# A change to a kernel

A Trainium2 kernel in raw Bass. Each change is traced through the code before it is run; then its result is given, and at the end why.

## The inputs

From the reference program:

~~~python
kernel_name = 'mk_rec_standalone_d1_rec_r8_06926e'
_drawn_inputs = setup_inputs
def setup_inputs(seed: int=0):
    np.random.seed(seed)
    _w = jnp.asarray
    def _rec_inputs():
        import jax
        import jax.numpy as jnp
        _rk = jax.random.key(seed)
        r_inputs = -0.000292821 + 1.00034 * jax.random.normal(jax.random.fold_in(_rk, 1), (1024, 32, 64), jnp.float32)
        return r_inputs
    r_inputs = _rec_inputs()
    def _L0_rec_setup():
        import jax, jax.numpy as jnp
        import numpy as np
        B, F_SIZE, DIM = (256, 32, 64)
        LAYER_SIZES = (128, 128)
        def _cin_forward(inputs, Ws, bs):
            batch, _, dim = inputs.shape
            x0 = inputs
            h = inputs
            finals = []
            n_layers = len(Ws)
            for i in range(n_layers):
                H = h.shape[1]
                M = x0.shape[1]
                z = jnp.einsum('bhd,bmd->bhmd', h, x0).reshape(batch, H * M, dim)
                out = jnp.einsum('bcd,oc->bod', z, Ws[i]) + bs[i][None, :, None]
                out = jax.nn.relu(out)
                size = Ws[i].shape[0]
                if i != n_layers - 1:
                    h = out[:, :size // 2, :]
                    finals.append(out[:, size // 2:, :])
                else:
                    finals.append(out)
            result = jnp.concatenate(finals, axis=1)
            return jnp.sum(result, axis=-1)
        key = jax.random.key(seed)
        k1, k2, k3 = jax.random.split(key, 3)
        inputs = jax.random.normal(k1, (B, F_SIZE, DIM), dtype=jnp.float32)
        W0 = jax.random.normal(k2, (128, F_SIZE * F_SIZE), dtype=jnp.float32) * 0.03
        b0 = jnp.zeros((128,), dtype=jnp.float32)
        W1 = jax.random.normal(k3, (128, 64 * F_SIZE), dtype=jnp.float32) * 0.03
        b1 = jnp.zeros((128,), dtype=jnp.float32)
        return {'inputs': inputs, 'W0': W0, 'b0': b0, 'W1': W1, 'b1': b1}
    _L0_rec_all = _L0_rec_setup()
    _L0_rec_in = {k: v for k, v in _L0_rec_all.items() if k in ('W0', 'b0', 'W1', 'b1')}
    del _L0_rec_all
    return {'r_inputs': r_inputs, 'L0_rec_W0': _L0_rec_in['W0'], 'L0_rec_b0': _L0_rec_in['b0'], 'L0_rec_W1': _L0_rec_in['W1'], 'L0_rec_b1': _L0_rec_in['b1']}
def setup_inputs(seed=0):
    import zlib
    import numpy as np
    out = dict(_drawn_inputs(seed))
    spreads = {'L0_rec_b0': (0.0, 0.1), 'L0_rec_b1': (0.0, 0.1)}
    factors = {}
    for name, (base, spread) in spreads.items():
        noise = np.random.default_rng([zlib.crc32(name.encode()), seed]).standard_normal(out[name].shape)
        drawn = base * np.exp(spread * noise) if base else spread * noise
        out[name] = jnp.asarray(drawn.astype(out[name].dtype))
    for name, factor in factors.items():
        out[name] = (out[name] * factor).astype(out[name].dtype)
    return out
~~~

## The kernel

This version passes the check below.

~~~python
from contextlib import ExitStack
import concourse.bass as bass
from concourse import mybir
F32 = mybir.dt.float32
F32R = mybir.dt.float32r
ALU = mybir.AluOpType
ACT = mybir.ActivationFunctionType
AX_X = mybir.AxisListType.X
P = 128
N = 512
DIM = 64
BPC = N // DIM
BODY = 4
RING = 4
GPC = 5
LOADS = 5
def past(count, n):
    return not isinstance(count, int) or count >= n
def build(nc, xT, w0, w0swap, w1, wuv, sel, b0, b1, outT):
    S = xT.shape[1]
    CHUNKS = S // N
    BATCH = S // DIM
    assert CHUNKS % BODY == 0 and (BODY * GPC) % RING == 0
    with ExitStack() as ctx:
        def sb(name, shape, dt=F32):
            return ctx.enter_context(nc.sbuf_tensor(name, shape, dt))
        def sem(name):
            return ctx.enter_context(nc.semaphore(name))
        q = sb("q", [P, BODY, 4, N])
        a = sb("a", [P, BODY, N])
        uv = sb("uv", [P, BODY, 2, N])
        z = sb("z", [P, RING, 4, N])
        zuv = sb("zuv", [P, 2, N])
        w0_sb = sb("w0_sb", [P, 4, P])
        w0s_sb = sb("w0s_sb", [P, 4, P])
        w1_sb = sb("w1_sb", [P, 16, P])
        wuv_sb = sb("wuv_sb", [P, P])
        sel_sb = sb("sel_sb", [P, 4, P])
        selr = sb("selr", [P, 4, P], F32R)
        b0_sb = sb("b0_sb", [P, 1])
        b1_sb = sb("b1_sb", [P, 1])
        r0 = sb("r0", [P, 2, N])
        hs = sb("hs", [P, 2, N], F32R)
        r1 = sb("r1", [P, 2, N])
        sum0 = sb("sum0", [P, BATCH])
        sum1 = sb("sum1", [P, BATCH])
        p_ps = ctx.enter_context(nc.psum_tensor("p_ps", [P, 4, N], F32))
        out0 = ctx.enter_context(nc.psum_tensor("out0", [P, 2, N], F32))
        out1 = ctx.enter_context(nc.psum_tensor("out1", [P, 2, N], F32))
        weights_loaded = sem("weights_loaded")
        x_loaded = [sem(f"x_loaded{s}") for s in range(BODY)]
        w_ready = sem("w_ready")
        sel_ready = sem("sel_ready")
        z_ready = sem("z_ready")
        zuv_ready = sem("zuv_ready")
        group_done = sem("group_done")
        layer0_done = sem("layer0_done")
        r0_ready = sem("r0_ready")
        hh_ready = sem("hh_ready")
        hl_ready = sem("hl_ready")
        p_ready = sem("p_ready")
        r1_ready = sem("r1_ready")
        sum0_ready = sem("sum0_ready")
        sum1_ready = sem("sum1_ready")
        stored = sem("stored")
        block = ctx.enter_context(nc.Block())
        def x_rows(pattern, row, c):
            return bass.AP(xT.tensor, row * S + c * N, [[st * S, n] for st, n in pattern] + [[1, N]])
        def run(eng, chunk):
            for c in range(BODY):
                chunk(c, c)
            with eng.Fori(BODY, CHUNKS - BODY, BODY) as base:
                for k in range(BODY):
                    chunk(base + k, k)
            for k in range(BODY):
                chunk(CHUNKS - BODY + k, k)
        def group1(c, j):
            return c * GPC + 2 + j - (isinstance(c, int) and c == CHUNKS - 1)
        def slot1(c, k, j):
            return (k * GPC + 2 + j - (isinstance(c, int) and c == CHUNKS - 1)) % RING
        def visit(c):
            return c // BODY + 1
        @block.sync
        def _(sp):
            def load(c, k):
                if past(c, BODY):
                    sp.wait_ge(z_ready, (c - BODY) * GPC + 6)
                sp.dma_start(q[:, k], x_rows([(0, 16), (4, 8), (1, 4)], 0, c)).then_inc(x_loaded[k], 16)
                sp.dma_start(a[0:96, k], x_rows([(4, 3), (1, 4), (4, 8)], 4, c)).then_inc(x_loaded[k], 16)
                sp.dma_start(a[96:128, k], x_rows([(1, 4), (4, 8)], 44, c)).then_inc(x_loaded[k], 16)
                sp.dma_start(uv[:, k, 0], x_rows([(0, 8), (1, 16)], 0, c)).then_inc(x_loaded[k], 16)
                sp.dma_start(uv[:, k, 1], x_rows([(0, 2), (1, 64)], 76, c)).then_inc(x_loaded[k], 16)
            run(sp, load)
            sp.wait_ge(sum0_ready, CHUNKS)
            sp.wait_ge(sum1_ready, CHUNKS)
            sp.dma_start(outT[0:64, :], sum0[64:128, :]).then_inc(stored, 16)
            sp.dma_start(outT[64:192, :], sum1[:, :]).then_inc(stored, 16)
            sp.wait_ge(stored, 32)
        @block.scalar
        def _(act):
            for dst, src in ((w0_sb, w0), (w0s_sb, w0swap), (w1_sb, w1), (wuv_sb, wuv), (sel_sb, sel), (b0_sb, b0), (b1_sb, b1)):
                act.dma_start(dst[:], src).then_inc(weights_loaded, 16)
            act.wait_ge(weights_loaded, 7 * 16)
            nc.scalar.activation(selr[:], sel_sb[:], ACT.Copy).then_inc(sel_ready, 1)
            def relu0(c, k):
                act.wait_ge(layer0_done, c + 1)
                if past(c, 2):
                    act.wait_ge(sum0_ready, c - 1)
                    act.wait_ge(hl_ready, c - 1)
                    act.wait_ge(p_ready, c - 1)
                nc.scalar.activation(r0[:, k % 2], out0[:, k % 2], ACT.Relu, bias=b0_sb[:]).then_inc(r0_ready, 1)
                nc.scalar.activation(hs[0:64, k % 2], out0[0:64, k % 2], ACT.Relu, bias=b0_sb[0:64]).then_inc(hh_ready, 1)
            def relu1(c, k):
                act.wait_ge(group_done, group1(c, 3) + 1)
                if past(c, 2):
                    act.wait_ge(sum1_ready, c - 1)
                nc.scalar.activation(r1[:, k % 2], out1[:, k % 2], ACT.Relu, bias=b1_sb[:]).then_inc(r1_ready, 1)
            relu0(0, 0)
            def chunk(c, k):
                if past(c, 1):
                    relu1(c - 1, (k - 1) % BODY)
                if not (isinstance(c, int) and c + 1 >= CHUNKS):
                    relu0(c + 1, (k + 1) % BODY)
            run(act, chunk)
            relu1(CHUNKS - 1, BODY - 1)
        @block.vector
        def _(dve):
            dve.wait_ge(weights_loaded, 7 * 16)
            nc.vector.tensor_tensor(w0_sb[:], w0_sb[:], w0s_sb[:], ALU.add).then_inc(w_ready, 1)
            def products0(c, k, g, slot):
                dve.wait_ge(x_loaded[k], 16 * LOADS * visit(c))
                if past(g, RING):
                    dve.wait_ge(group_done, g - RING + 1)
                nc.vector.tensor_tensor(z[:, slot], a[:, k].unsqueeze(1).to_broadcast([P, 4, N]), q[:, k], ALU.mult).then_inc(z_ready, 1)
                if past(c, 2):
                    dve.wait_ge(layer0_done, c - 1)
                nc.vector.tensor_tensor(zuv[:, k % 2], uv[:, k, 0], uv[:, k, 1], ALU.mult).then_inc(zuv_ready, 1)
            def products1(c, k, j, g, slot):
                if j == 0:
                    dve.wait_ge(p_ready, c + 1)
                if past(g, RING):
                    dve.wait_ge(group_done, g - RING + 1)
                nc.vector.tensor_tensor(z[:, slot], p_ps[:], q[:, k, j].unsqueeze(1).to_broadcast([P, 4, N]), ALU.mult).then_inc(z_ready, 1)
            def low_h(c, k):
                dve.wait_ge(r0_ready, c + 1)
                dve.wait_ge(hh_ready, c + 1)
                nc.vector.tensor_tensor(hs[64:128, k % 2], r0[0:64, k % 2], hs[0:64, k % 2].bitcast(F32), ALU.subtract).then_inc(hl_ready, 1)
            def sums0(c, k):
                nc.vector.tensor_reduce(sum0[64:128, bass.ds(c * BPC, BPC)], r0[64:128, k % 2].rearrange("p (b d) -> p b d", d=DIM), AX_X, ALU.add).then_inc(sum0_ready, 1)
            def sums1(c, k):
                dve.wait_ge(r1_ready, c + 1)
                nc.vector.tensor_reduce(sum1[:, bass.ds(c * BPC, BPC)], r1[:, k % 2].rearrange("p (b d) -> p b d", d=DIM), AX_X, ALU.add).then_inc(sum1_ready, 1)
            products0(0, 0, 0, 0)
            products0(1, 1, 1, 1)
            low_h(0, 0)
            sums0(0, 0)
            def chunk(c, k):
                for j in range(4):
                    products1(c, k, j, group1(c, j), slot1(c, k, j))
                    if j == 2 and not (isinstance(c, int) and c + 1 >= CHUNKS):
                        low_h(c + 1, (k + 1) % BODY)
                if not (isinstance(c, int) and c + 1 >= CHUNKS):
                    sums0(c + 1, (k + 1) % BODY)
                if past(c, 1):
                    sums1(c - 1, (k - 1) % BODY)
                if not (isinstance(c, int) and c + 2 >= CHUNKS):
                    products0(c + 2, (k + 2) % BODY, c * GPC + 6, (k * GPC + 6) % RING)
            run(dve, chunk)
            sums1(CHUNKS - 1, BODY - 1)
        @block.tensor
        def _(pe):
            pe.wait_ge(w_ready, 1)
            pe.wait_ge(sel_ready, 1)
            def contract0(c, k, g, slot):
                if past(c, 2):
                    pe.wait_ge(r0_ready, c - 1)
                    pe.wait_ge(hh_ready, c - 1)
                pe.wait_ge(z_ready, g + 1)
                for j in range(4):
                    last = nc.tensor.matmul(out0[:, k % 2], w0_sb[:, j], z[:, slot, j], start=j == 0, stop=False)
                last.then_inc(group_done, 1)
                pe.wait_ge(zuv_ready, c + 1)
                nc.tensor.matmul(out0[:, k % 2], wuv_sb[0:64], zuv[0:64, k % 2], start=False, stop=True).then_inc(layer0_done, 1)
            def contract1(c, k, j, g, slot):
                if j == 0 and past(c, 2):
                    pe.wait_ge(r1_ready, c - 1)
                pe.wait_ge(z_ready, g + 1)
                for i in range(4):
                    last = nc.tensor.matmul(out1[:, k % 2], w1_sb[:, 4 * j + i], z[:, slot, i], start=j + i == 0, stop=j + i == 6)
                last.then_inc(group_done, 1)
            def select(c, k):
                pe.wait_ge(hl_ready, c + 1)
                pe.wait_ge(hh_ready, c + 1)
                if past(c, 1):
                    pe.wait_ge(z_ready, c * GPC + 1)
                for i in range(4):
                    last = nc.tensor.matmul(p_ps[:, i], selr[:, i], hs[:, k % 2], start=True, stop=True)
                last.then_inc(p_ready, 1)
            contract0(0, 0, 0, 0)
            contract0(1, 1, 1, 1)
            select(0, 0)
            def chunk(c, k):
                for j in range(4):
                    contract1(c, k, j, group1(c, j), slot1(c, k, j))
                    if j == 1 and not (isinstance(c, int) and c + 1 >= CHUNKS):
                        select(c + 1, (k + 1) % BODY)
                if not (isinstance(c, int) and c + 2 >= CHUNKS):
                    contract0(c + 2, (k + 2) % BODY, c * GPC + 6, (k * GPC + 6) % RING)
            run(pe, chunk)
def kernel(r_inputs, L0_rec_W0, L0_rec_b0, L0_rec_W1, L0_rec_b1):
    import numpy as np
    import concourse.bacc as bacc
    from concourse.bass_utils import run_bass_kernel_spmd
    x = np.asarray(r_inputs)
    B, M, D = x.shape
    xT = np.ascontiguousarray(np.transpose(x, (1, 0, 2))).reshape(M, B * D)
    f = np.arange(16)
    xT = np.concatenate([xT, xT[0:12], xT[16:32], xT[16:32]] + [xT[4 * (f // 4) + e] for e in range(4)], axis=0)
    s, i, mb = (t.reshape(-1) for t in np.meshgrid(np.arange(4), np.arange(4), np.arange(8), indexing="ij"))
    block = np.where(s < 3, (mb + s + 1) % 8, 4 + mb % 4)
    fa = 4 * block + i
    w0t = np.ascontiguousarray(np.asarray(L0_rec_W0).T)
    w0t = np.concatenate([w0t, np.zeros((1, 128), w0t.dtype)], axis=0)
    fq = 4 * mb[:, None] + np.arange(4)[None, :]
    w0 = w0t[fa[:, None] * 32 + fq]
    w0swap = w0t[np.where((block != mb)[:, None], fq * 32 + fa[:, None], 1024)]
    wuv = np.concatenate([w0t[f * 32 + 4 * (f // 4) + e] for e in range(4)], axis=0)
    wuv = np.concatenate([wuv, wuv], axis=0)
    w1 = np.asarray(L0_rec_W1).reshape(128, 16, 4, 8, 4).transpose(1, 3, 4, 2, 0).reshape(128, 16, 128)
    sel = np.zeros((128, 4, 128), np.float32)
    r = np.arange(128)
    for ii in range(4):
        sel[4 * (r // 8) + ii, ii, r] = 1
        sel[64 + 4 * (r // 8) + ii, ii, r] = 1
    arrays = {"xT": xT, "w0": w0, "w0swap": w0swap, "w1": w1, "wuv": wuv, "sel": sel,
              "b0": np.asarray(L0_rec_b0).reshape(128, 1), "b1": np.asarray(L0_rec_b1).reshape(128, 1)}
    arrays = {n: np.ascontiguousarray(v) for n, v in arrays.items()}
    nc = bacc.Bacc("TRN2", target_bir_lowering=False, num_devices=1)
    args = [nc.dram_tensor(n, v.shape, mybir.dt.from_np(v.dtype), kind="ExternalInput").ap() for n, v in arrays.items()]
    outT = nc.dram_tensor("outT", (192, B), F32, kind="ExternalOutput").ap()
    build(nc, *args, outT)
    res = run_bass_kernel_spmd(nc, [arrays], core_ids=[0])
    return np.ascontiguousarray(res.results[0]["outT"].T)
~~~

## The check

Each version is built for the chip and then run in the instruction-level simulator with its race detector on. The run must end, and the outputs must be finite and agree with the reference within bounds. A version can fail by a data race, a semaphore race, a deadlock, NaN or inf, wrong values, a read of memory that it has not written, or a refusal by the build. The simulator fills memory that was never written with NaN and refuses most reads of bytes that still belong to an earlier tile.

## Change 1, to the kernel above

~~~diff
--- before.py
+++ after.py
@@ -13,10 +13,18 @@
 BODY = 4
 RING = 4
 GPC = 5
-LOADS = 5
+LOADS = 7
+BY_POOL = (3, 3, 2, 3, 2)
+BY_DVE = (0, 0, 0, 0, 2)
+SPLIT = tuple(p + d for p, d in zip(BY_POOL, BY_DVE))
+NATIVE1 = [4 * j + n for j in range(4) for n in range(SPLIT[j], 4)]
+PAIRS = 40
+COPY1, COPY2, COPY3 = [(0, 0, 40)], [(40, 0, 24), (104, 24, 16)], [(64, 0, 40)]
+UVP = 3 * PAIRS
+ROW_BLOCKS, ROW_OPPOSITE, ROW_PAIRS = 4, 44, 76
 def past(count, n):
     return not isinstance(count, int) or count >= n
-def build(nc, xT, w0, w0swap, w1, wuv, sel, b0, b1, outT):
+def build(nc, xT, w0, w0swap, w1, sel, takes, b0, b1, outT):
     S = xT.shape[1]
     CHUNKS = S // N
     BATCH = S // DIM
@@ -24,35 +32,56 @@
     with ExitStack() as ctx:
         def sb(name, shape, dt=F32):
             return ctx.enter_context(nc.sbuf_tensor(name, shape, dt))
+        def ps(name, shape):
+            return ctx.enter_context(nc.psum_tensor(name, shape, F32))
         def sem(name):
             return ctx.enter_context(nc.semaphore(name))
         q = sb("q", [P, BODY, 4, N])
-        a = sb("a", [P, BODY, N])
-        uv = sb("uv", [P, BODY, 2, N])
+        auv = sb("auv", [P, 2, 3, N])
         z = sb("z", [P, RING, 4, N])
-        zuv = sb("zuv", [P, 2, N])
-        w0_sb = sb("w0_sb", [P, 4, P])
-        w0s_sb = sb("w0s_sb", [P, 4, P])
-        w1_sb = sb("w1_sb", [P, 16, P])
-        wuv_sb = sb("wuv_sb", [P, P])
-        sel_sb = sb("sel_sb", [P, 4, P])
+        zh = sb("zh", [P, RING, 4, N], F32R)
+        zl = sb("zl", [P, RING, 4, N], F32R)
+        zuv = sb("zuv", [P, N], F32R)
+        staged_w1 = z[:, RING - 2].rearrange("p s n -> p (s n)").rearrange("p (s o) -> p s o", o=P)
+        staged = z[:, RING - 1].rearrange("p s n -> p (s n)").rearrange("p (s o) -> p s o", o=P)
+        staged_w0, staged_w0swap, staged_sel = staged[:, 0:5], staged[:, 5:10], staged[:, 10:14]
+        w0f = sb("w0f", [P, 5, P])
+        w0h = sb("w0h", [P, 5, P], F32R)
+        w0l = sb("w0l", [P, 5, P], F32R)
+        wuv_low = sb("wuv_low", [P, P])
+        wuv = sb("wuv", [P, P], F32R)
+        w1f = sb("w1f", [P, max(1, len(NATIVE1)), P])
+        w1h = sb("w1h", [P, 16, P], F32R)
+        w1l = sb("w1l", [P, 16, P], F32R)
         selr = sb("selr", [P, 4, P], F32R)
+        takes_sb = sb("takes_sb", [P, 2])
         b0_sb = sb("b0_sb", [P, 1])
         b1_sb = sb("b1_sb", [P, 1])
-        r0 = sb("r0", [P, 2, N])
         hs = sb("hs", [P, 2, N], F32R)
-        r1 = sb("r1", [P, 2, N])
+        r1 = sb("r1", [P, N])
         sum0 = sb("sum0", [P, BATCH])
         sum1 = sb("sum1", [P, BATCH])
-        p_ps = ctx.enter_context(nc.psum_tensor("p_ps", [P, 4, N], F32))
-        out0 = ctx.enter_context(nc.psum_tensor("out0", [P, 2, N], F32))
-        out1 = ctx.enter_context(nc.psum_tensor("out1", [P, 2, N], F32))
-        weights_loaded = sem("weights_loaded")
+        p_ps = ps("p_ps", [P, 4, N])
+        au_ps = ps("au_ps", [P, 2, N])
+        out0 = ps("out0", [P, N])
+        out1 = ps("out1", [P, N])
+        w0_loaded = sem("w0_loaded")
+        w1_loaded = sem("w1_loaded")
         x_loaded = [sem(f"x_loaded{s}") for s in range(BODY)]
-        w_ready = sem("w_ready")
-        sel_ready = sem("sel_ready")
+        w0f_ready = sem("w0f_ready")
+        w0h_ready = sem("w0h_ready")
+        w0l_ready = sem("w0l_ready")
+        selr_ready = sem("selr_ready")
+        w1h_ready = sem("w1h_ready")
+        w1l_ready = sem("w1l_ready")
+        au_ready = sem("au_ready")
         z_ready = sem("z_ready")
-        zuv_ready = sem("zuv_ready")
+        zh_ready = sem("zh_ready")
+        zl_pool_ready = sem("zl_pool_ready")
+        zl_dve_ready = sem("zl_dve_ready")
+        uv_ready = sem("uv_ready")
+        uvh_ready = sem("uvh_ready")
+        uvl_ready = sem("uvl_ready")
         group_done = sem("group_done")
         layer0_done = sem("layer0_done")
         r0_ready = sem("r0_ready")
@@ -64,32 +93,48 @@
         sum1_ready = sem("sum1_ready")
         stored = sem("stored")
         block = ctx.enter_context(nc.Block())
-        def x_rows(pattern, row, c):
-            return bass.AP(xT.tensor, row * S + c * N, [[st * S, n] for st, n in pattern] + [[1, N]])
+        def is_last(c, n=1):
+            return isinstance(c, int) and c >= CHUNKS - n
+        def group1(c, j):
+            return c * GPC + 2 + j - is_last(c)
+        def slot1(c, k, j):
+            return (k * GPC + 2 + j - is_last(c)) % RING
+        def group0(c):
+            return c if isinstance(c, int) and c < 2 else (c - 2) * GPC + 6
+        def slot0(c, k):
+            return c % RING if isinstance(c, int) and c < 2 else ((k - 2) % BODY * GPC + 6) % RING
+        def among1(c, j, slabs):
+            has = [n > 0 for n in slabs]
+            return 2 * has[4] + c * sum(has) + sum(has[:j + 1]) - (has[4] and is_last(c))
+        def among0(c, slabs):
+            has = [n > 0 for n in slabs]
+            return (c + 1) * has[4] if isinstance(c, int) and c < 2 else 2 * has[4] + (c - 1) * sum(has)
         def run(eng, chunk):
-            for c in range(BODY):
-                chunk(c, c)
+            for k in range(BODY):
+                chunk(k, k)
             with eng.Fori(BODY, CHUNKS - BODY, BODY) as base:
                 for k in range(BODY):
                     chunk(base + k, k)
             for k in range(BODY):
                 chunk(CHUNKS - BODY + k, k)
-        def group1(c, j):
-            return c * GPC + 2 + j - (isinstance(c, int) and c == CHUNKS - 1)
-        def slot1(c, k, j):
-            return (k * GPC + 2 + j - (isinstance(c, int) and c == CHUNKS - 1)) % RING
-        def visit(c):
-            return c // BODY + 1
+        def next_(k, n=1):
+            return (k + n) % BODY
+        def x_rows(pattern, row, c):
+            return bass.AP(xT.tensor, row * S + c * N, [[step * S, n] for step, n in pattern] + [[1, N]])
         @block.sync
         def _(sp):
             def load(c, k):
                 if past(c, BODY):
                     sp.wait_ge(z_ready, (c - BODY) * GPC + 6)
                 sp.dma_start(q[:, k], x_rows([(0, 16), (4, 8), (1, 4)], 0, c)).then_inc(x_loaded[k], 16)
-                sp.dma_start(a[0:96, k], x_rows([(4, 3), (1, 4), (4, 8)], 4, c)).then_inc(x_loaded[k], 16)
-                sp.dma_start(a[96:128, k], x_rows([(1, 4), (4, 8)], 44, c)).then_inc(x_loaded[k], 16)
-                sp.dma_start(uv[:, k, 0], x_rows([(0, 8), (1, 16)], 0, c)).then_inc(x_loaded[k], 16)
-                sp.dma_start(uv[:, k, 1], x_rows([(0, 2), (1, 64)], 76, c)).then_inc(x_loaded[k], 16)
+                if past(c, 2):
+                    sp.wait_ge(au_ready, c - 1)
+                    sp.wait_ge(uv_ready, c - 1)
+                sp.dma_start(auv[0:96, k % 2, 0], x_rows([(4, 3), (1, 4), (4, 8)], ROW_BLOCKS, c)).then_inc(x_loaded[k], 16)
+                sp.dma_start(auv[96:128, k % 2, 0], x_rows([(1, 4), (4, 8)], ROW_OPPOSITE, c)).then_inc(x_loaded[k], 16)
+                for first, pair, n in COPY1 + COPY2 + COPY3:
+                    sp.dma_start(auv[first:first + n, k % 2, 1:3],
+                                 x_rows([(1, n), (PAIRS, 2)], ROW_PAIRS + pair, c)).then_inc(x_loaded[k], 16)
             run(sp, load)
             sp.wait_ge(sum0_ready, CHUNKS)
             sp.wait_ge(sum1_ready, CHUNKS)
@@ -98,114 +143,219 @@
             sp.wait_ge(stored, 32)
         @block.scalar
         def _(act):
-            for dst, src in ((w0_sb, w0), (w0s_sb, w0swap), (w1_sb, w1), (wuv_sb, wuv), (sel_sb, sel), (b0_sb, b0), (b1_sb, b1)):
-                act.dma_start(dst[:], src).then_inc(weights_loaded, 16)
-            act.wait_ge(weights_loaded, 7 * 16)
-            nc.scalar.activation(selr[:], sel_sb[:], ACT.Copy).then_inc(sel_ready, 1)
-            def relu0(c, k):
+            for dst, src in ((staged_w0, w0), (staged_w0swap, w0swap), (takes_sb[:], takes), (b0_sb[:], b0)):
+                act.dma_start(dst, src).then_inc(w0_loaded, 16)
+            for dst, src in [(staged_sel, sel), (staged_w1, w1), (b1_sb[:], b1)] + [(w1f[:, n], w1[:, slab]) for n, slab in enumerate(NATIVE1)]:
+                act.dma_start(dst, src).then_inc(w1_loaded, 16)
+            def fetch(c, k):
+                act.wait_ge(x_loaded[k], 16 * LOADS * (c // BODY + 1))
+                if past(c, 1):
+                    act.wait_ge(z_ready, group0(c - 1) + 1)
+                    act.wait_ge(uvl_ready, c)
+                nc.scalar.activation(au_ps[:], auv[:, k % 2, 0:2], ACT.Copy).then_inc(au_ready, 1)
+            def high(j, group, slot):
+                if SPLIT[j]:
+                    act.wait_ge(z_ready, group + 1)
+                    nc.scalar.activation(zh[:, slot, 0:SPLIT[j]], z[:, slot, 0:SPLIT[j]], ACT.Copy).then_inc(zh_ready, 1)
+            def high_uv(c):
+                act.wait_ge(uv_ready, c + 1)
+                if past(c, 1):
+                    act.wait_ge(layer0_done, c)
+                nc.scalar.activation(zuv[0:UVP], au_ps[0:UVP, 1], ACT.Copy).then_inc(uvh_ready, 1)
+            def relu_h(c, k):
                 act.wait_ge(layer0_done, c + 1)
+                nc.scalar.activation(out0[0:64], out0[0:64], ACT.Relu, bias=b0_sb[0:64]).then_inc(r0_ready, 1)
                 if past(c, 2):
-                    act.wait_ge(sum0_ready, c - 1)
-                    act.wait_ge(hl_ready, c - 1)
                     act.wait_ge(p_ready, c - 1)
-                nc.scalar.activation(r0[:, k % 2], out0[:, k % 2], ACT.Relu, bias=b0_sb[:]).then_inc(r0_ready, 1)
-                nc.scalar.activation(hs[0:64, k % 2], out0[0:64, k % 2], ACT.Relu, bias=b0_sb[0:64]).then_inc(hh_ready, 1)
-            def relu1(c, k):
+                act.wait_ge(r0_ready, c + 1)
+                nc.scalar.activation(hs[0:64, k % 2], out0[0:64], ACT.Copy).then_inc(hh_ready, 1)
+            def sums0(c):
+                for b in range(BPC):
+                    row = out0[64:128, b * DIM:(b + 1) * DIM]
+                    last = nc.scalar.activation(row, row, ACT.Relu, bias=b0_sb[64:128],
+                                                accum_out=sum0[64:128, bass.ds(c * BPC + b, 1)])
+                last.then_inc(sum0_ready, 1)
+            def relu1(c):
                 act.wait_ge(group_done, group1(c, 3) + 1)
-                if past(c, 2):
-                    act.wait_ge(sum1_ready, c - 1)
-                nc.scalar.activation(r1[:, k % 2], out1[:, k % 2], ACT.Relu, bias=b1_sb[:]).then_inc(r1_ready, 1)
-            relu0(0, 0)
+                if past(c, 1):
+                    act.wait_ge(sum1_ready, c)
+                nc.scalar.activation(r1[:], out1[:], ACT.Relu, bias=b1_sb[:]).then_inc(r1_ready, 1)
+            fetch(0, 0)
+            act.wait_ge(w0f_ready, 1)
+            nc.scalar.activation(w0h[:], w0f[:], ACT.Copy).then_inc(w0h_ready, 1)
+            high(4, group0(0), slot0(0, 0))
+            high_uv(0)
+            act.wait_ge(w1_loaded, (3 + len(NATIVE1)) * 16)
+            nc.scalar.activation(selr[:], staged_sel, ACT.Copy).then_inc(selr_ready, 1)
+            nc.scalar.activation(w1h[:], staged_w1, ACT.Copy).then_inc(w1h_ready, 1)
+            fetch(1, 1)
+            high(4, group0(1), slot0(1, 1))
+            relu_h(0, 0)
+            sums0(0)
+            high_uv(1)
             def chunk(c, k):
-                if past(c, 1):
-                    relu1(c - 1, (k - 1) % BODY)
-                if not (isinstance(c, int) and c + 1 >= CHUNKS):
-                    relu0(c + 1, (k + 1) % BODY)
+                high(0, group1(c, 0), slot1(c, k, 0))
+                if past(c, 1):
+                    relu1(c - 1)
+                high(1, group1(c, 1), slot1(c, k, 1))
+                if not is_last(c):
+                    relu_h(c + 1, next_(k))
+                high(2, group1(c, 2), slot1(c, k, 2))
+                if not is_last(c, 2):
+                    fetch(c + 2, next_(k, 2))
+                if not is_last(c):
+                    sums0(c + 1)
+                high(3, group1(c, 3), slot1(c, k, 3))
+                if not is_last(c, 2):
+                    high(4, group0(c + 2), slot0(c + 2, next_(k, 2)))
+                    high_uv(c + 2)
             run(act, chunk)
-            relu1(CHUNKS - 1, BODY - 1)
+            relu1(CHUNKS - 1)
+        @block.gpsimd
+        def _(pool):
+            def low(j, highs, slot):
+                if BY_POOL[j]:
+                    pool.wait_ge(zh_ready, highs)
+                    nc.gpsimd.tensor_tensor(zl[:, slot, 0:BY_POOL[j]], z[:, slot, 0:BY_POOL[j]],
+                                            zh[:, slot, 0:BY_POOL[j]].bitcast(F32), ALU.subtract).then_inc(zl_pool_ready, 1)
+            low(4, among0(0, SPLIT), slot0(0, 0))
+            low(4, among0(1, SPLIT), slot0(1, 1))
+            def chunk(c, k):
+                for j in range(4):
+                    low(j, among1(c, j, SPLIT), slot1(c, k, j))
+                if not is_last(c, 2):
+                    low(4, among0(c + 2, SPLIT), slot0(c + 2, next_(k, 2)))
+            run(pool, chunk)
         @block.vector
         def _(dve):
-            dve.wait_ge(weights_loaded, 7 * 16)
-            nc.vector.tensor_tensor(w0_sb[:], w0_sb[:], w0s_sb[:], ALU.add).then_inc(w_ready, 1)
-            def products0(c, k, g, slot):
-                dve.wait_ge(x_loaded[k], 16 * LOADS * visit(c))
-                if past(g, RING):
-                    dve.wait_ge(group_done, g - RING + 1)
-                nc.vector.tensor_tensor(z[:, slot], a[:, k].unsqueeze(1).to_broadcast([P, 4, N]), q[:, k], ALU.mult).then_inc(z_ready, 1)
+            def products0(c, k):
+                slot = slot0(c, k)
+                dve.wait_ge(x_loaded[k], 16 * LOADS * (c // BODY + 1))
+                dve.wait_ge(au_ready, c + 1)
                 if past(c, 2):
-                    dve.wait_ge(layer0_done, c - 1)
-                nc.vector.tensor_tensor(zuv[:, k % 2], uv[:, k, 0], uv[:, k, 1], ALU.mult).then_inc(zuv_ready, 1)
-            def products1(c, k, j, g, slot):
+                    dve.wait_ge(group_done, group0(c) - RING + 1)
+                nc.vector.tensor_tensor(z[:, slot], au_ps[:, 0].unsqueeze(1).to_broadcast([P, 4, N]), q[:, k], ALU.mult).then_inc(z_ready, 1)
+            def products_uv(k):
+                nc.vector.tensor_tensor(au_ps[0:UVP, 1], au_ps[0:UVP, 1], auv[0:UVP, k % 2, 2], ALU.mult).then_inc(uv_ready, 1)
+            def products1(c, k, j):
+                slot = slot1(c, k, j)
                 if j == 0:
                     dve.wait_ge(p_ready, c + 1)
-                if past(g, RING):
-                    dve.wait_ge(group_done, g - RING + 1)
+                if past(group1(c, j), RING):
+                    dve.wait_ge(group_done, group1(c, j) - RING + 1)
                 nc.vector.tensor_tensor(z[:, slot], p_ps[:], q[:, k, j].unsqueeze(1).to_broadcast([P, 4, N]), ALU.mult).then_inc(z_ready, 1)
+            def low(j, highs, slot):
+                if BY_DVE[j]:
+                    dve.wait_ge(zh_ready, highs)
+                    some = slice(BY_POOL[j], SPLIT[j])
+                    nc.vector.tensor_tensor(zl[:, slot, some], z[:, slot, some], zh[:, slot, some].bitcast(F32), ALU.subtract).then_inc(zl_dve_ready, 1)
+            def low_uv(c):
+                dve.wait_ge(uvh_ready, c + 1)
+                nc.vector.tensor_tensor(zuv[64:64 + PAIRS], au_ps[64:64 + PAIRS, 1], zuv[64:64 + PAIRS].bitcast(F32), ALU.subtract).then_inc(uvl_ready, 1)
             def low_h(c, k):
-                dve.wait_ge(r0_ready, c + 1)
                 dve.wait_ge(hh_ready, c + 1)
-                nc.vector.tensor_tensor(hs[64:128, k % 2], r0[0:64, k % 2], hs[0:64, k % 2].bitcast(F32), ALU.subtract).then_inc(hl_ready, 1)
-            def sums0(c, k):
-                nc.vector.tensor_reduce(sum0[64:128, bass.ds(c * BPC, BPC)], r0[64:128, k % 2].rearrange("p (b d) -> p b d", d=DIM), AX_X, ALU.add).then_inc(sum0_ready, 1)
-            def sums1(c, k):
+                nc.vector.tensor_tensor(hs[64:128, k % 2], out0[0:64], hs[0:64, k % 2].bitcast(F32), ALU.subtract).then_inc(hl_ready, 1)
+            def sums1(c):
                 dve.wait_ge(r1_ready, c + 1)
-                nc.vector.tensor_reduce(sum1[:, bass.ds(c * BPC, BPC)], r1[:, k % 2].rearrange("p (b d) -> p b d", d=DIM), AX_X, ALU.add).then_inc(sum1_ready, 1)
-            products0(0, 0, 0, 0)
-            products0(1, 1, 1, 1)
+                nc.vector.tensor_reduce(sum1[:, bass.ds(c * BPC, BPC)], r1[:].rearrange("p (b d) -> p b d", d=DIM), AX_X, ALU.add).then_inc(sum1_ready, 1)
+            dve.wait_ge(w0_loaded, 4 * 16)
+            nc.vector.tensor_tensor(w0f[:], staged_w0, staged_w0swap, ALU.add).then_inc(w0f_ready, 1)
+            products0(0, 0)
+            products_uv(0)
+            dve.wait_ge(w0h_ready, 1)
+            nc.vector.tensor_tensor(w0l[:], w0f[:], w0h[:].bitcast(F32), ALU.subtract).then_inc(w0l_ready, 1)
+            dve.wait_ge(w0l_ready, 1)
+            nc.vector.tensor_scalar(wuv_low[:], w0l[:, 4].bitcast(F32), takes_sb[:, 1:2], None, ALU.mult).then_inc(w0l_ready, 1)
+            dve.wait_ge(w0l_ready, 2)
+            nc.vector.scalar_tensor_tensor(wuv[:], w0h[:, 4].bitcast(F32), takes_sb[:, 0:1], wuv_low[:], ALU.mult, ALU.add).then_inc(w0l_ready, 1)
+            low(4, among0(0, SPLIT), slot0(0, 0))
+            low_uv(0)
+            products0(1, 1)
+            products_uv(1)
+            dve.wait_ge(w1h_ready, 1)
+            nc.vector.tensor_tensor(w1l[:], staged_w1, w1h[:].bitcast(F32), ALU.subtract).then_inc(w1l_ready, 1)
             low_h(0, 0)
-            sums0(0, 0)
+            dve.wait_ge(w1l_ready, 1)
+            dve.wait_ge(selr_ready, 1)
             def chunk(c, k):
-                for j in range(4):
-                    products1(c, k, j, group1(c, j), slot1(c, k, j))
-                    if j == 2 and not (isinstance(c, int) and c + 1 >= CHUNKS):
-                        low_h(c + 1, (k + 1) % BODY)
-                if not (isinstance(c, int) and c + 1 >= CHUNKS):
-                    sums0(c + 1, (k + 1) % BODY)
-                if past(c, 1):
-                    sums1(c - 1, (k - 1) % BODY)
-                if not (isinstance(c, int) and c + 2 >= CHUNKS):
-                    products0(c + 2, (k + 2) % BODY, c * GPC + 6, (k * GPC + 6) % RING)
+                products1(c, k, 0)
+                if not is_last(c):
+                    low(4, among0(c + 1, SPLIT), slot0(c + 1, next_(k)))
+                    low_uv(c + 1)
+                products1(c, k, 1)
+                low(0, among1(c, 0, SPLIT), slot1(c, k, 0))
+                products1(c, k, 2)
+                low(1, among1(c, 1, SPLIT), slot1(c, k, 1))
+                products1(c, k, 3)
+                low(2, among1(c, 2, SPLIT), slot1(c, k, 2))
+                if not is_last(c):
+                    low_h(c + 1, next_(k))
+                if past(c, 1):
+                    sums1(c - 1)
+                if not is_last(c, 2):
+                    products0(c + 2, next_(k, 2))
+                    products_uv(k)
+                low(3, among1(c, 3, SPLIT), slot1(c, k, 3))
             run(dve, chunk)
-            sums1(CHUNKS - 1, BODY - 1)
+            sums1(CHUNKS - 1)
         @block.tensor
         def _(pe):
-            pe.wait_ge(w_ready, 1)
-            pe.wait_ge(sel_ready, 1)
-            def contract0(c, k, g, slot):
-                if past(c, 2):
-                    pe.wait_ge(r0_ready, c - 1)
-                    pe.wait_ge(hh_ready, c - 1)
-                pe.wait_ge(z_ready, g + 1)
-                for j in range(4):
-                    last = nc.tensor.matmul(out0[:, k % 2], w0_sb[:, j], z[:, slot, j], start=j == 0, stop=False)
+            def contract(out, slot, j, among, opens, closes, wf, wh, wl):
+                if SPLIT[j]:
+                    pe.wait_ge(zh_ready, among(SPLIT))
+                for n in range(SPLIT[j]):
+                    nc.tensor.matmul(out, wh(n), zh[:, slot, n], start=opens and n == 0, stop=False)
+                    last = nc.tensor.matmul(out, wl(n), zh[:, slot, n], start=False, stop=False)
+                for n in range(SPLIT[j], 4):
+                    last = nc.tensor.matmul(out, wf(n), z[:, slot, n], start=opens and n == 0, stop=closes and n == 3 and not SPLIT[j])
+                if BY_DVE[j]:
+                    pe.wait_ge(zl_dve_ready, among(BY_DVE))
+                if BY_POOL[j]:
+                    pe.wait_ge(zl_pool_ready, among(BY_POOL))
+                for n in range(SPLIT[j]):
+                    last = nc.tensor.matmul(out, wh(n), zl[:, slot, n], start=False, stop=closes and n == SPLIT[j] - 1)
                 last.then_inc(group_done, 1)
-                pe.wait_ge(zuv_ready, c + 1)
-                nc.tensor.matmul(out0[:, k % 2], wuv_sb[0:64], zuv[0:64, k % 2], start=False, stop=True).then_inc(layer0_done, 1)
-            def contract1(c, k, j, g, slot):
-                if j == 0 and past(c, 2):
-                    pe.wait_ge(r1_ready, c - 1)
-                pe.wait_ge(z_ready, g + 1)
-                for i in range(4):
-                    last = nc.tensor.matmul(out1[:, k % 2], w1_sb[:, 4 * j + i], z[:, slot, i], start=j + i == 0, stop=j + i == 6)
-                last.then_inc(group_done, 1)
+            def contract0(c, k):
+                if past(c, 1):
+                    pe.wait_ge(hl_ready, c)
+                    pe.wait_ge(sum0_ready, c)
+                pe.wait_ge(z_ready, group0(c) + 1)
+                contract(out0[:], slot0(c, k), 4, lambda slabs: among0(c, slabs), True, False,
+                         lambda n: w0f[:, n], lambda n: w0h[:, n], lambda n: w0l[:, n])
+                pe.wait_ge(uvh_ready, c + 1)
+                pe.wait_ge(uvl_ready, c + 1)
+                nc.tensor.matmul(out0[:], wuv[0:UVP], zuv[0:UVP], start=False, stop=True).then_inc(layer0_done, 1)
+            def contract1(c, k, j):
+                if j == 0 and past(c, 1):
+                    pe.wait_ge(r1_ready, c)
+                pe.wait_ge(z_ready, group1(c, j) + 1)
+                contract(out1[:], slot1(c, k, j), j, lambda slabs: among1(c, j, slabs), j == 0, j == 3,
+                         lambda n: w1f[:, NATIVE1.index(4 * j + n)], lambda n: w1h[:, 4 * j + n], lambda n: w1l[:, 4 * j + n])
             def select(c, k):
                 pe.wait_ge(hl_ready, c + 1)
-                pe.wait_ge(hh_ready, c + 1)
-                if past(c, 1):
-                    pe.wait_ge(z_ready, c * GPC + 1)
+                if past(c, 1):
+                    pe.wait_ge(z_ready, group1(c - 1, 3) + 1)
                 for i in range(4):
                     last = nc.tensor.matmul(p_ps[:, i], selr[:, i], hs[:, k % 2], start=True, stop=True)
                 last.then_inc(p_ready, 1)
-            contract0(0, 0, 0, 0)
-            contract0(1, 1, 1, 1)
+            pe.wait_ge(w0h_ready, 1)
+            pe.wait_ge(w0l_ready, 3)
+            contract0(0, 0)
+            pe.wait_ge(selr_ready, 1)
             select(0, 0)
+            contract0(1, 1)
+            pe.wait_ge(w1_loaded, (3 + len(NATIVE1)) * 16)
+            pe.wait_ge(w1h_ready, 1)
+            pe.wait_ge(w1l_ready, 1)
             def chunk(c, k):
-                for j in range(4):
-                    contract1(c, k, j, group1(c, j), slot1(c, k, j))
-                    if j == 1 and not (isinstance(c, int) and c + 1 >= CHUNKS):
-                        select(c + 1, (k + 1) % BODY)
-                if not (isinstance(c, int) and c + 2 >= CHUNKS):
-                    contract0(c + 2, (k + 2) % BODY, c * GPC + 6, (k * GPC + 6) % RING)
+                contract1(c, k, 0)
+                contract1(c, k, 1)
+                if not is_last(c):
+                    select(c + 1, next_(k))
+                contract1(c, k, 2)
+                contract1(c, k, 3)
+                if not is_last(c, 2):
+                    contract0(c + 2, next_(k, 2))
             run(pe, chunk)
 def kernel(r_inputs, L0_rec_W0, L0_rec_b0, L0_rec_W1, L0_rec_b1):
     import numpy as np
@@ -213,30 +363,36 @@
     from concourse.bass_utils import run_bass_kernel_spmd
     x = np.asarray(r_inputs)
     B, M, D = x.shape
-    xT = np.ascontiguousarray(np.transpose(x, (1, 0, 2))).reshape(M, B * D)
-    f = np.arange(16)
-    xT = np.concatenate([xT, xT[0:12], xT[16:32], xT[16:32]] + [xT[4 * (f // 4) + e] for e in range(4)], axis=0)
+    fields = np.ascontiguousarray(np.transpose(x, (1, 0, 2))).reshape(M, B * D)
+    pairs = np.array([(4 * k + i, 4 * k + j) for k in range(4) for i in range(4) for j in range(i, 4)])
+    xT = np.concatenate([fields, fields[0:12], fields[16:32], fields[16:32], fields[pairs[:, 0]], fields[pairs[:, 1]]], axis=0)
     s, i, mb = (t.reshape(-1) for t in np.meshgrid(np.arange(4), np.arange(4), np.arange(8), indexing="ij"))
     block = np.where(s < 3, (mb + s + 1) % 8, 4 + mb % 4)
-    fa = 4 * block + i
-    w0t = np.ascontiguousarray(np.asarray(L0_rec_W0).T)
-    w0t = np.concatenate([w0t, np.zeros((1, 128), w0t.dtype)], axis=0)
+    fa = (4 * block + i)[:, None]
     fq = 4 * mb[:, None] + np.arange(4)[None, :]
-    w0 = w0t[fa[:, None] * 32 + fq]
-    w0swap = w0t[np.where((block != mb)[:, None], fq * 32 + fa[:, None], 1024)]
-    wuv = np.concatenate([w0t[f * 32 + 4 * (f // 4) + e] for e in range(4)], axis=0)
-    wuv = np.concatenate([wuv, wuv], axis=0)
+    w0t = np.concatenate([np.asarray(L0_rec_W0).T, np.zeros((1, 128), np.float32)], axis=0)
+    rows = np.full((P, 5), 1024)
+    swapped = np.full((P, 5), 1024)
+    rows[:, 0:4] = fa * 32 + fq
+    swapped[:, 0:4] = np.where(block[:, None] != mb[:, None], fq * 32 + fa, 1024)
+    takes = np.zeros((P, 2), np.float32)
+    for part, copy in ((0, COPY1), (1, COPY2), (0, COPY3)):
+        for first, pair, n in copy:
+            u, v = pairs[pair:pair + n, 0], pairs[pair:pair + n, 1]
+            rows[first:first + n, 4] = u * 32 + v
+            swapped[first:first + n, 4] = np.where(u != v, v * 32 + u, 1024)
+            takes[first:first + n, part] = 1
     w1 = np.asarray(L0_rec_W1).reshape(128, 16, 4, 8, 4).transpose(1, 3, 4, 2, 0).reshape(128, 16, 128)
-    sel = np.zeros((128, 4, 128), np.float32)
-    r = np.arange(128)
-    for ii in range(4):
-        sel[4 * (r // 8) + ii, ii, r] = 1
-        sel[64 + 4 * (r // 8) + ii, ii, r] = 1
-    arrays = {"xT": xT, "w0": w0, "w0swap": w0swap, "w1": w1, "wuv": wuv, "sel": sel,
+    sel = np.zeros((P, 4, P), np.float32)
+    r = np.arange(P)
+    for n in range(4):
+        sel[4 * (r // 8) + n, n, r] = 1
+        sel[64 + 4 * (r // 8) + n, n, r] = 1
+    arrays = {"xT": xT, "w0": w0t[rows], "w0swap": w0t[swapped], "w1": w1, "sel": sel, "takes": takes,
               "b0": np.asarray(L0_rec_b0).reshape(128, 1), "b1": np.asarray(L0_rec_b1).reshape(128, 1)}
-    arrays = {n: np.ascontiguousarray(v) for n, v in arrays.items()}
+    arrays = {name: np.ascontiguousarray(a) for name, a in arrays.items()}
     nc = bacc.Bacc("TRN2", target_bir_lowering=False, num_devices=1)
-    args = [nc.dram_tensor(n, v.shape, mybir.dt.from_np(v.dtype), kind="ExternalInput").ap() for n, v in arrays.items()]
+    args = [nc.dram_tensor(name, a.shape, mybir.dt.from_np(a.dtype), kind="ExternalInput").ap() for name, a in arrays.items()]
     outT = nc.dram_tensor("outT", (192, B), F32, kind="ExternalOutput").ap()
     build(nc, *args, outT)
     res = run_bass_kernel_spmd(nc, [arrays], core_ids=[0])
~~~

### Trace

1. The diff, hunk by hunk.
- Constants: `LOADS` 5→7, `SPLIT` = (3,3,2,3,4), `NATIVE1` = [3,7,10,11,15], `UVP` = 120, partition ranges `COPY1..3`.
- Buffers: `a`, `uv` become `auv` [P,2,3,N]. New `zh`, `zl` and split weights; `zuv` becomes [P,N] in F32R. Weights are staged in `z` slots 2 and 3. PSUM: `p_ps` 4 banks, `au_ps` 2, `out0` 1, `out1` 1. New semaphores.
- Helpers: `group0`, `slot0`, `among0`, `among1`.
- SP: loads into `auv`, with waits on `au_ready` and `uv_ready`.
- ACT: `fetch` (`auv`→`au_ps`), `high`, `high_uv`, in-place `relu_h`, `sums0` with `accum_out`.
- New Pool block: `low` into `zl`.
- DVE: products from `au_ps`, the low parts, the weight split.
- PE: three-term `contract`, and a matmul over 120 partitions.
- Host: pair rows in `xT`, five weight slabs, `takes`.

2. Space. `q`, `z`, `zh`, `zl` take 4×32768 = 131072 B. Add `auv` 12288, `zuv` 2048, `w0f/h/l` 7680, `wuv_low`+`wuv` 1024, `w1f` 2560, `w1h/l` 16384, `selr` 2048, `hs` 4096, `r1` 2048, sums 8192, small vectors 16. The total is 189456 B, about 185 KiB against roughly 208 usable. PSUM is 4+2+1+1 = 8 banks, an exact fit.

3. Load count. One `q` DMA, two for plane 0, four for `COPY1 + COPY2 + COPY3`: 7 = `LOADS`. `fetch(0,0)` waits for 112, the full count. `w0_loaded` receives 4 DMAs and is waited at 64; `w1_loaded` receives 3+5 and is waited at 128. `xT` has 32+12+32+80 = 156 rows; the highest pair row is 76+39+40 = 155.

4. Who writes `auv` before `fetch` reads it? Plane 0 is written by `auv[0:96, k % 2, 0]` and `auv[96:128, k % 2, 0]`, all 128 partitions. Planes 1 and 2 are written only by `auv[first:first + n, k % 2, 1:3]`:
- (0,0,40) → 0:40
- (40,0,24) → 40:64
- (104,24,16) → 104:120
- (64,0,40) → 64:104

The union is 0:120. `fetch` issues `nc.scalar.activation(au_ps[:], auv[:, k % 2, 0:2], ACT.Copy)`, which reads planes 0 and 1 on partitions 0:128. No DMA, memset or engine write names `auv[120:128, :, 1]`. In `fetch(0,0)`, 8 partitions × 2048 B are therefore read unwritten, on every schedule. It is ACT's first compute instruction and needs only the chunk-0 loads.

5. Does that content travel further? It lands as NaN in `au_ps[120:128, 1]`. `products_uv` and `high_uv` read `[0:UVP, 1]`, `low_uv` reads `[64:104, 1]`, the matmul uses `zuv[0:UVP]`, and `products0` reads plane 0. The NaN stays out of the outputs; the fault is the read itself, which the check lists as a failure.

6. Operand legality. Pool's `low` touches `zl`, `z`, `zh`, all SBUF. `products0`, `products_uv`, `low_uv` and `low_h` each take one PSUM tensor input. The PSUM writes of `fetch`, `relu_h`, `sums0` and `products_uv` are 4-byte. DVE ops with two SBUF inputs start both at partition 0. All DMAs are F32→F32, so none casts. On a float32r output from GpSimd and on a register-indexed `accum_out`, the Trainium skill does not say; these remain a small build risk.

7. Staging in `z`. Is slot 2 or 3 overwritten early? The first writer of slot 2 is `products1(0,0,0)`, behind `dve.wait_ge(w1l_ready, 1)`, whose producer waited on `w1h_ready`. Slot 3's readers are the `w0f` add, complete through `w0f_ready`→`w0h_ready`, and the `selr` copy, covered by `dve.wait_ge(selr_ready, 1)`. The prologue products use slots 0 and 1.

8. Ring counts. With `SPLIT`: `among0(0)`=1, `among0(1)`=2, `among1(0,j)`=3..6, `among0(2)`=7, matching ACT's order of `high`. With `BY_DVE`: `among0(2)` = 2+1 = 3, the third DVE `low`.
- Middle, c=10: groups 52..55; `group0(12)` = 56; slot (0·5+6)... with k=0 gives 6%4 = 2? `slot0(12, next_(2,2)=0)` is ((0−2)%4·5+6)%4 = 16%4 = 0 = 56%4, so it agrees.
- End: chunk 126 has groups 632..635, no `products0(128)` follows, and `group1(127,0)` = 636, slot (15+2−1)%4 = 0 = 636%4. `among1(127,0,SPLIT)` = 2+635+1−1 = 637.

Reuse of `z`, `zh`, `zl` hangs on `group_done`, raised by the last matmul, which comes after the `zl_*_ready` waits. The Trainium skill, TensorE: Matmul & The Clock Gate, states that matmuls end in program order, so the single increment covers the group.

9. `auv` and `au_ps` reuse. `load(2)` waits `au_ready` 1 and `uv_ready` 1, both readers of parity 0. `fetch(1)` waits `z_ready` 1 for bank 0 and `uvl_ready` 1 for bank 1; `low_uv(0)` followed `uvh_ready` 1. `high_uv(c)` rewrites `zuv` after `layer0_done` c. Each overwrite has its wait.

10. Single-buffered `out0`, `out1`, `r1`. `contract0(c)` waits `hl_ready` c and `sum0_ready` c, replacing the removed `r0_ready`/`hh_ready` waits. The Copy in `relu_h` follows `act.wait_ge(r0_ready, c + 1)`. ACT's `sums0` on `out0[64:128]` is unordered against DVE's `low_h` on `out0[0:64]`: same bank, different quadrants. The Trainium skill, PSUM — Partial Sum Buffer, reports such pairs running clean. It also comes after `layer0_done` 1, far later than step 4. `contract1(c,0)` waits `r1_ready` c, and `relu1(c)` waits `sum1_ready` c.

11. Deadlock? PE's `contract0(1,1)` needs `zl_dve_ready` 2 and `uvl_ready` 2, issued in DVE chunk 0 after `products1(0,0,0)`, which needs `p_ready` 1 from `select(0,0)`, placed before it. In steady state `select(c+1)` needs `low_h(c+1)`, behind `products1(c,3)`, which waits `group_done` 5c+2, reached by group 5c+1 = `group0(c+1)` from PE's previous chunk. `relu_h(c+1)` needs that same contraction's `layer0_done`. No cycle forms.

12. Values. `takes` selects the high weight on 0:40 and 64:104 and the low weight on 40:64 and 104:120. `zuv` holds high products, except 64:104 where `low_uv` leaves the low part. That yields hi·hi + hi·lo + lo·hi over the 40 pairs of blocks 0..3; blocks 4..7 keep their diagonal in the `s == 3` rows. `start` is set once per accumulation group, each in its own bank.

13. Weighing. One fault is certain on every schedule and is met first: `fetch(0,0)` reads `auv[120:128, 0, 1]`, which nothing wrote. Below it rank a build refusal of the operands left open in step 6, a report of the same read as NaN on the way, and a conflict on the `out0` bank. Since the dead NaN reaches no output, a pass stays possible if the read goes unreported. The run is expected to stop on the read of unwritten memory.

Verdict before the run: it reads memory that it has not written, or goes out of bounds (chance of passing: 17 in 100).

### Result

The version read memory that it had not written, or went out of bounds.

~~~text
RuntimeError: Attempt to read data for sbuf tensor auv (id: 7) accessed memory that's partially uninitialized
~~~

## Trying a fix

Step 4 found this fault: the uninitialized part of `auv` that the message reports is `auv[120:128, :, 1]`, read by `fetch`. Copying plane 1 only over `0:UVP` cures it there.

~~~diff
--- before.py
+++ after.py
@@ -153,5 +153,6 @@
                     act.wait_ge(z_ready, group0(c - 1) + 1)
                     act.wait_ge(uvl_ready, c)
-                nc.scalar.activation(au_ps[:], auv[:, k % 2, 0:2], ACT.Copy).then_inc(au_ready, 1)
+                nc.scalar.activation(au_ps[:, 0], auv[:, k % 2, 0], ACT.Copy)
+                nc.scalar.activation(au_ps[0:UVP, 1], auv[0:UVP, k % 2, 1], ACT.Copy).then_inc(au_ready, 1)
             def high(j, group, slot):
                 if SPLIT[j]:
~~~

Both copies now read only bytes that the DMAs wrote, and every reader of `au_ps` bank 1 stays within `0:UVP`. Counts and space are unchanged. The single `au_ready` increment relies on ScalarE finishing its copies in order, as `sums0` does over eight activations. The larger risk is what the early stop hid: `accum_out` at a register-held column, and ScalarE and VectorE sharing the `out0` bank. A pass is more likely than not. Chance of passing: 77 in 100.

The patched version passed the check.

The run confirms that the copy of plane 1 was the read reported and that the check accepts one `au_ready` increment behind two copies; it proves nothing about a chip, where the patched version was not run. The patch cures the fault and adds no wait. It gives up the single activation over both planes, for one more ScalarE instruction per chunk. A further load over partitions 120:128, with `LOADS` raised to 8, is another place to mend, untested.

## Why change 1 failed

The rule comes from the check: a copy may not read SBUF bytes that nothing wrote, even where no output uses them.

Before the change each load of `uv[:, k, 0]` and `uv[:, k, 1]` filled all 128 partitions, 8 × 16 and 2 × 64 rows, so a full-height read was safe.

By the code only the checker objects: the stale bytes stay in rows that no later line reads. On a chip this is not run.

The trace in hindsight. Step 4 decided it and holds: it sets the union of the pair loads against the partitions that `fetch` reads.

The failing run settles the doubt of step 13: the read is reported although it reaches no output, and as unwritten memory, not as NaN. The build accepted the float32r output from GpSimd and the register-indexed `accum_out` that step 6 left open. The patched version keeps those lines and the shared `out0` bank of step 10 unchanged, so none of them fails the check; that pass settles nothing about the chip.

To carry over. When a change fills a tile by several DMAs over partition ranges, form the union of the ranges for each plane and compare it with the slice of every reader, above all a full-height `[:]` copy that spans several planes. The check refuses the read even where the extra partitions are never used.
